# A change to a kernel

A Trainium2 kernel in raw Bass. Each change is traced through the code before it is run; then its result is given, and at the end why.

## The inputs

From the reference program:

~~~python
kernel_name = 'mk_adaln_d1_jaxref_r8_9a4510'
~~~

The reference program's inputs, by name, type and shape:

~~~text
L0_attn_x: float32 [8, 512, 128]
L0_attn_norm_w: float32 [128]
L0_attn_Wq: float32 [64, 128]
L0_attn_Wk: float32 [64, 128]
L0_attn_Wv: float32 [64, 128]
L0_attn_wi_w: float32 [1, 128]
L0_attn_wi_b: float32 [1]
L0_attn_wf_w: float32 [1, 128]
L0_attn_wf_b: float32 [1]
L0_attn_Wo: float32 [64, 128]
L0_attn_bo: float32 [64]
L0_attn_Wout: float32 [128, 64]
L0_ffn_Wr: float32 [128, 8]
L0_ffn_br: float32 [8]
L0_ffn_W1: float32 [8, 128, 256]
L0_ffn_b1: float32 [8, 256]
L0_ffn_W2: float32 [8, 256, 128]
L0_ffn_b2: float32 [8, 128]
L0_c: float32 [8, 128]
L0_wmod: float32 [128, 768]
~~~

## The kernel

This version passes the check below. Parts that the changes do not touch are left out, as marked.

~~~python
import concourse.bass as bass
from concourse import mybir
from contextlib import ExitStack
def adaln_mlstm_moe_kernel(
    nc: bass.Bass,
    x_in: bass.AP,
    norm_w: bass.AP,
    Wq: bass.AP,
    Wk: bass.AP,
    Wv: bass.AP,
    wi_w: bass.AP,
    wi_b: bass.AP,
    wf_w: bass.AP,
    wf_b: bass.AP,
    Wo: bass.AP,
    bo: bass.AP,
    Wout: bass.AP,
    Wr: bass.AP,
    br: bass.AP,
    W1: bass.AP,
    b1: bass.AP,
    W2: bass.AP,
# ... lines 23 to 26 left out
):
# ... lines 28 to 30 left out
    ALU = mybir.AluOpType
    ACT = mybir.ActivationFunctionType
    P = 128
    B, T, D = x_in.shape
    DH = Wq.shape[0]
    E = Wr.shape[1]
    FF = W1.shape[2]
    NT = T // P
    NU = FF // P
    N = E * NU
    LAG = 3
    NMOD = wmod.shape[1] // D
    LN_EPS, RMS_EPS = 1e-5, 1e-6
    SCALE = float(DH) ** -0.5
    FAR = 1e30
    NZ = DH + 2
    NVO = NZ + DH
    NS = DH + 1
    LO, LO2 = 32, 64
    GK = P
    R_C, R_B1, R_WI, R_WF, R_NORM, R_END = 0, B, B + E * NU, B + E * NU + 1, B + E * NU + 2, B + E * NU + 3
    WIDTH = [T - P * j for j in range(NT)]
    START = [sum(WIDTH[:j]) for j in range(NT)]
    NW = sum(WIDTH)
    CONSTS = 8 + E
    POOL_STEPS = (1, 8, 9, 10, 11, 12, 13, 14, 15)
    BEFORE_LAST_STEPS = (1, 8, 12, 13, 15)
    LAST_STEPS = (1, 4, 6, 8, 10, 12)
    WIDE_FILL = {8: 1, 9: 1, 10: 1, 11: 1, 12: 1, 13: 2}
    CHUNKS = ((0, 1), (1, 2), (2, 4), (4, E))
    ctx = ExitStack()
    with ctx:
        def sb(name, shape, dt=fp32):
            return ctx.enter_context(nc.sbuf_tensor(name, shape, dt))
        def sem(name):
            return ctx.enter_context(nc.semaphore(name))
        ident = sb("ident", [P, P])
        ones = sb("ones", [P, P])
        warm = sb("warm", [P, P])
        tri = sb("tri", [P, P])
        far = sb("far", [P, P])
        mean_col = sb("mean_col", [P, 1])
        neg_row = sb("neg_row", [1, T])
        iota_e = sb("iota_e", [P, E])
        minus_half = sb("minus_half", [P, NT])
        mask_e = sb("mask_e", [P, N, E])
        small_rows = sb("small_rows", [R_END, D])
        qk_raw = sb("qk_raw", [2 * DH, D])
        vo_raw = sb("vo_raw", [2 * DH, D])
        wout_raw = sb("wout_raw", [D, DH])
        wmod_sb = sb("wmod_sb", [D, NMOD * D])
        w1_raw = sb("w1_raw", [D, E, FF])
        w2_raw = sb("w2_raw", [P, E, NU, D])
        b2_raw = sb("b2_raw", [GK, D])
        wr_sb = sb("wr_sb", [D, E])
        zb_bc = sb("zb_bc", [P, 2])
        bo_bc = sb("bo_bc", [P, DH])
        br_bc = sb("br_bc", [P, E])
        cols = sb("cols", [P, R_END])
        silu_c = sb("silu_c", [P, B])
        tanh_c = sb("tanh_c", [P, B])
        mods = sb("mods", [P, NMOD, B])
        sign_g = sb("sign_g", [P, 2, B])
        mag_g = sb("mag_g", [P, 2, B])
        wqk = sb("wqk", [D, 2 * DH])
        wvzo = sb("wvzo", [D, NVO])
        woutT = sb("woutT", [DH, D])
        diag_ga = sb("diag_ga", [P, B, D])
        wout_ga = sb("wout_ga", [DH, B, D])
        w1_hi = sb("w1_hi", [D, E, FF], fp32r)
        w1_lo = sb("w1_lo", [D, E, FF], fp32r)
        w2_hi = sb("w2_hi", [P, E, NU, D], fp32r)
        w2_lo = sb("w2_lo", [P, E, NU, D], fp32r)
        neg_b1 = sb("neg_b1", [P, N])
        b1_sel = sb("b1_sel", [P, N, LO2 + E])
        b2_parts3 = sb("b2_parts3", [GK, D], fp32r)
        x_all = sb("x_all", [P, B * T])
        h2_hi = sb("h2_hi", [D, 2 * T], fp32r)
        h2_lo = sb("h2_lo", [D, 2 * T], fp32r)
        gate_rows = sb("gate_rows", [LO2 + E, T])
        gateT = sb("gateT", [GK, 2 * T], fp32r)
        gate_bc = [sb(f"gate_bc{k}", [P, E, T]) for k in range(2)]
        gates_d = nc.dram_tensor("gates_d", [B, E * T], fp32).ap()
        stats = [sb(f"stats{k}", [P, NT, 6]) for k in range(2)]
        mv = [sb(f"mv{k}", [P, NT, 2]) for k in range(2)]
        var_eps = [sb(f"var_eps{k}", [P, NT]) for k in range(2)]
        rstd = [sb(f"rstd{k}", [P, NT]) for k in range(2)]
        xn = [sb(f"xn{k}", [P, NT, D]) for k in range(2)]
        hT = sb("hT", [D, T])
        h_ga = sb("h_ga", [D, T])
        sq = sb("sq", [D, T])
        ms_eps = sb("ms_eps", [P, NT])
        rms = sb("rms", [P, NT])
        rms2 = sb("rms2", [P, NT])
        rms_inv = sb("rms_inv", [P, NT])
        kk = sb("kk", [2 * DH, T], fp32r)
        qq = sb("qq", [2 * DH, T], fp32r)
        qz = sb("qz", [2 * DH, T], fp32r)
        zg = sb("zg", [P, NT, 2])
        zp = sb("zp", [P, NT - 1])
        vs = sb("vs", [P, NT, NS])
        zo = sb("zo", [P, NT, DH])
        th = sb("th", [P, NT, DH])
        a_col = sb("a_col", [P, NT])
        m_row = sb("m_row", [1, T])
        mb = sb("mb", [P, NT, P])
        ew = sb("ew", [P, NW])
        den = sb("den", [P, NT])
        rden = sb("rden", [P, NT])
        uh = sb("uh", [P, NT, DH])
        hh = sb("hh", [P, NT, DH])
        hhT = sb("hhT", [DH, T])
        h2T = sb("h2T", [D, T])
        lg = sb("lg", [P, NT, E])
        mx = sb("mx", [P, NT, 8])
        ix = sb("ix", [P, NT, 8], u32)
        top_d = sb("top_d", [P, NT])
        top_e2 = sb("top_e2", [P, NT])
        top_s = sb("top_s", [P, NT])
        top_g = sb("top_g", [P, 2, NT])
        gate_a = sb("gate_a", [P, NT, E])
        gate_b = sb("gate_b", [P, NT, E])
        gates = sb("gates", [P, NT, LO2 + LO])
        hg = [sb(f"hg{k}", [P, T]) for k in range(4)]
        hg_hi = [sb(f"hg_hi{k}", [P, T], fp32r) for k in range(4)]
        hg_lo = [sb(f"hg_lo{k}", [P, T], fp32r) for k in range(4)]
        y_sb = sb("y_sb", [D, T])
        bank = [ctx.enter_context(nc.psum_tensor(f"bank{k}", [P, 512], fp32)) for k in range(8)]
        up_bank, b2_bank = bank[0:4], bank[4]
        bA, bB, bC = bank[5], bank[6], bank[7]
        s_small = sem("s_small")
# ... lines 162 to 209 left out
        s_kqlo = sem("s_kqlo")
        s_qz = sem("s_qz")
        s_ms = sem("s_ms")
        s_mse = sem("s_mse")
        s_rms = sem("s_rms")
        s_rms2 = sem("s_rms2")
        s_vz = sem("s_vz")
        s_z = sem("s_z")
        s_zp = sem("s_zp")
        s_v = sem("s_v")
        s_zo = sem("s_zo")
        s_th = sem("s_th")
        s_F = sem("s_F")
        s_a = sem("s_a")
        s_aT = sem("s_aT")
        s_M = sem("s_M")
        s_Mb = sem("s_Mb")
        s_mask = sem("s_mask")
        s_E = sem("s_E")
        s_S = sem("s_S")
        s_P = sem("s_P")
        s_pv = sem("s_pv")
        s_den = sem("s_den")
        s_rd = sem("s_rd")
        s_hh = sem("s_hh")
        s_hhT = sem("s_hhT")
        s_hhc = sem("s_hhc")
        s_x1p = sem("s_x1p")
        s_x1 = sem("s_x1")
        s_x2T = sem("s_x2T")
        s_h2 = sem("s_h2")
        s_h2hi = sem("s_h2hi")
        s_h2lo = sem("s_h2lo")
        s_lgp = sem("s_lgp")
        s_lg = sem("s_lg")
        s_mx = sem("s_mx")
        s_ix = sem("s_ix")
        s_td = sem("s_td")
        s_te = sem("s_te")
        s_ts = sem("s_ts")
        s_g1 = sem("s_g1")
        s_g2 = sem("s_g2")
        s_gab2 = sem("s_gab2")
        s_gates = sem("s_gates")
        s_gT = sem("s_gT")
        s_grow = sem("s_grow")
        s_gfirstT = sem("s_gfirstT")
        s_gfirst = sem("s_gfirst")
        s_gst = sem("s_gst")
        s_gbc = [sem(f"s_gbc{k}") for k in range(len(CHUNKS))]
        s_ghi = sem("s_ghi")
        s_glo = sem("s_glo")
        s_up = sem("s_up")
        s_hg = sem("s_hg")
        s_hghi = sem("s_hghi")
        s_lo_dve = sem("s_lo_dve")
        s_lo_pool = sem("s_lo_pool")
        s_dn = sem("s_dn")
        s_ysb = sem("s_ysb")
        s_yT = sem("s_yT")
        s_o = sem("s_o")
        s_out = sem("s_out")
        def vzo(j, start, stop):
            o = j % 2 * NVO
            return (bA, bB)[j // 2][:, o + start:o + stop]
        def gate_bank(start):
            return bank[3] if start else bB
        def y_banks(b):
            return ((bB, 0, T // 2), (bA, T // 2, T)) if b == B - 1 else ((bank[4], 0, T),)
        FIRST_GATE_BANK = {0: bank[4], B - 1: bA}
        block = ctx.enter_context(nc.Block())
        x_v = x_in.rearrange("b (j p) d -> b p j d", p=P)
        out_v = out.rearrange("b (j p) d -> b p j d", p=P)
        def row(ap, b):
            return ap[:, bass.ds(b * T, T)]
        def row2(ap, b):
            return ap[:, b % 2 * T:(b % 2 + 1) * T]
        def bcast(ap, n):
            return ap.unsqueeze(2).to_broadcast([ap.shape[0], ap.shape[1], n])
        def wait_apart(eng, of, value):
            eng.wait_ge(of, value)
        def pool_steps(b):
            return LAST_STEPS if b == B - 1 else BEFORE_LAST_STEPS if b == B - 2 else POOL_STEPS
        def los(b, n, by_pool):
            whole = sum(1 for r in range(b) for m in range(N) if (m in pool_steps(r)) == by_pool)
            return whole + sum(1 for m in range(n + 1) if (m in pool_steps(b)) == by_pool)
        def last_turns(body):
            body(B - 3, True, True, False, lambda n: True)
            body(B - 2, True, False, False, lambda n: True)
            body(B - 1, False, False, False, lambda n: n < N)
        @block.sync
        def _(sp):
            def load_x(b, n, of):
                sp.dma_start(x_all[:, b * T:(b + n) * T].rearrange("p (j d) -> p j d", j=n * NT),
                             x_v[b:b + n].rearrange("b p j d -> p b j d").rearrange("p b j d -> p (b j) d")).then_inc(of, 16)
            sp.dma_start(small_rows[R_C:R_C + B, :], c_in).then_inc(s_small, 16)
            sp.dma_start(small_rows[R_B1:R_WI, :], b1.rearrange("e (u f) -> (e u) f", f=P)).then_inc(s_small, 16)
            sp.dma_start(small_rows[R_WI:R_WF, :], wi_w).then_inc(s_small, 16)
            load_x(0, 1, s_x0)
            sp.dma_start(wout_raw[:, :], Wout).then_inc(s_wqko, 16)
            sp.dma_start(wmod_sb[:, :], wmod).then_inc(s_wmod, 16)
            load_x(1, 1, s_x_row1)
            sp.dma_start(wr_sb[:, :], Wr).then_inc(s_bc, 16)
            sp.dma_start(zb_bc[:, 0:1], wi_b.partition_broadcast(P)).then_inc(s_bc, 16)
            sp.dma_start(zb_bc[:, 1:2], wf_b.partition_broadcast(P)).then_inc(s_bc, 16)
            sp.dma_start(bo_bc[:, :], bo.partition_broadcast(P)).then_inc(s_bc, 16)
            sp.dma_start(br_bc[:, :], br.partition_broadcast(P)).then_inc(s_bc, 16)
            sp.dma_start(w1_raw[:, :, :], W1.rearrange("e h f -> h e f")).then_inc(s_w1, 16)
            sp.dma_start(w2_raw[:, :, :, :].rearrange("f e u h -> f (e u) h"),
                         W2.rearrange("e (u f) h -> f (e u) h", f=P)).then_inc(s_w2, 16)
            sp.dma_start(b2_raw[0:E, :], b2).then_inc(s_b2, 16)
            sp.dma_start(b2_raw[LO:LO + E, :], b2).then_inc(s_b2, 16)
            sp.dma_start(b2_raw[LO2:LO2 + E, :], b2).then_inc(s_b2, 16)
            load_x(2, B - 2, s_x_rest)
            def gates_out(b):
                sp.wait_ge(s_grow, b + 1)
                sp.dma_start(gates_d[b].rearrange("(e t) -> e t", e=E), gate_rows[0:E, :]).then_inc(s_gst, 16)
                if b >= 2:
                    sp.wait_ge(s_hg, (b - 1) * N)
                sp.wait_ge(s_gst, 16 * (b + 1))
                for k, (lo, hi) in enumerate(CHUNKS):
                    if k == 0 and b in FIRST_GATE_BANK:
                        continue
                    sp.dma_start(gate_bc[b % 2][:, lo:hi, :].rearrange("p e t -> p (e t)"),
                                 gates_d[b, lo * T:hi * T].partition_broadcast(P)).then_inc(s_gbc[k], 16)
            gates_out(0)
            for b in range(B):
                if b + 1 < B:
                    gates_out(b + 1)
                halves = y_banks(b)
                for k, (bank_, c0, c1) in enumerate(halves):
                    sp.wait_ge(s_o, b + 1 + k)
                    sp.dma_start(out_v[b, :, c0 // P:c1 // P, :],
                                 row(x_all, b)[:, c0:c1].rearrange("p (j d) -> p j d", d=D)).then_inc(s_out, 16)
            sp.wait_ge(s_out, 16 * (B + 1))
        @block.gpsimd
        def _(pool):
            g = nc.gpsimd
            pool.dma_start(vo_raw[0:DH, :], Wv).then_inc(s_wvo, 16)
            pool.dma_start(vo_raw[DH:2 * DH, :], Wo).then_inc(s_wvo, 16)
            g.memset(ident[:, :], 0.0).then_inc(s_pool, 1)
            g.memset(tri[:, :], 1.0).then_inc(s_pool, 1)
            g.memset(far[:, :], 0.0).then_inc(s_pool, 1)
            g.memset(minus_half[:, :], -0.5).then_inc(s_const, 1)
            g.memset(qz[0:DH, :].bitcast(fp32), 0.0).then_inc(s_const, 1)
            pool.wait_ge(s_pool, 3)
            g.affine_select(out=ident[:, :], in_=ident[:, :], compare_op=ALU.not_equal, fill=1.0, base=0,
                            pattern=[[-1, P]], channel_multiplier=1).then_inc(s_const, 1)
            g.memset(ones[:, :], 1.0).then_inc(s_const, 1)
            g.memset(mean_col[:, :], 1.0 / D).then_inc(s_const, 1)
            g.memset(neg_row[:, :], -3e38).then_inc(s_const, 1)
            for e in range(E):
                g.memset(iota_e[:, e:e + 1], float(e)).then_inc(s_const, 1)
            g.affine_select(out=tri[:, :], in_=tri[:, :], compare_op=ALU.is_ge, fill=0.0, base=0,
                            pattern=[[1, P]], channel_multiplier=-1).then_inc(s_const, 1)
            g.affine_select(out=far[:, :], in_=far[:, :], compare_op=ALU.is_ge, fill=FAR, base=0,
                            pattern=[[1, P]], channel_multiplier=-1).then_inc(s_const, 1)
            pool.wait_ge(s_const, CONSTS)
            def norm(k, b, first=False):
                wait_apart(pool, s_mv[k], b + 1)
                g.tensor_scalar(var_eps[k][:, :], mv[k][:, :, 1], LN_EPS, None, ALU.add).then_inc(s_ve[k], 1)
                if k == 0 and not first:
                    wait_apart(pool, s_xT, b)
                g.tensor_tensor(xn[k][:, :, :], row(x_all, b).rearrange("p (j d) -> p j d", j=NT),
                                bcast(mv[k][:, :, 0], D), ALU.subtract).then_inc(s_xc[k], 1)
                pool.wait_ge(s_ve[k], b + 1)
                g.tensor_tensor(rstd[k][:, :], var_eps[k][:, :], minus_half[:, :], ALU.pow).then_inc(s_rs[k], 1)
                pool.wait_ge(s_xc[k], b + 1)
                wait_apart(pool, s_rs[k], b + 1)
                g.tensor_tensor(xn[k][:, :, :], xn[k][:, :, :], bcast(rstd[k][:, :], D), ALU.mult).then_inc(s_xn[k], 1)
            def body(b, end, start, ahead, live, opening=False):
                m1, m2 = b + 1, b + 2
                for t in range(LAG, N + LAG):
                    if t == 7 and end:
                        norm(1, m1)
                    if t == 8 and start:
                        pool.wait_ge(s_mse, m2 + 1)
                        g.tensor_tensor(rms[:, :], ms_eps[:, :], minus_half[:, :], ALU.pow).then_inc(s_rms, 1)
                    if t == (11 if opening else 9 if b == -2 else 5) and ahead:
                        norm(0, b + 3)
                    if t == 10 and end:
# ... lines 391 to 401 left out
            g.affine_select(out=mask_e[:, :, :], in_=mask_e[:, :, :], compare_op=ALU.not_equal, fill=1.0, base=0,
                            pattern=[[1, E], [0, NU], [-1, E]], channel_multiplier=0).then_inc(s_mask0, 1)
            body(-2, False, True, True, lambda n: False)
            body(-1, True, True, True, lambda n: n >= N, opening=True)
# ... lines 406 to 409 left out
        def _(act):
            a = nc.scalar
            act.dma_start(small_rows[R_WF:R_NORM, :], wf_w).then_inc(s_small, 16)
            act.dma_start(small_rows[R_NORM:R_END, :], norm_w.rearrange("(a n) -> a n", a=1)).then_inc(s_small, 16)
            act.dma_start(qk_raw[0:DH, :], Wq).then_inc(s_wqko, 16)
            act.dma_start(qk_raw[DH:2 * DH, :], Wk).then_inc(s_wqko, 16)
            act.wait_ge(s_cols, 1)
            a.activation(tanh_c[:, :], cols[:, R_C:R_C + B], ACT.Tanh, scale=0.5).then_inc(s_tanhc, 1)
            act.wait_ge(s_mods, 1)
            def weights(p, j):
                last = a.activation(ew[:, START[j]:START[j] + P], mb[:, j, :], ACT.Exp, bias=a_col[:, j:j + 1], scale=-1.0)
                if j < NT - 1:
                    last = a.activation(ew[:, START[j] + P:START[j] + WIDTH[j]], bB[:, P * (j + 1):T],
                                        ACT.Exp, bias=a_col[:, j:j + 1], scale=-1.0)
                last.then_inc(s_E, 1)
            def body(b, end, start, ahead, live, weights_hi=False, opening=False):
                m1, m2 = b + 1, b + 2
                for t in range(LAG, N + LAG):
                    if t == 10 and end:
                        a.activation(row2(h2_hi, m1), bC[:, :], ACT.Identity, bias=mods[:, 3, bass.ds(m1, 1)],
                                     scale=mods[:, 4, bass.ds(m1, 1)]).then_inc(s_h2hi, 1)
                    if t == 7 and start:
                        act.wait_ge(s_qk, m2 + 1)
                        a.activation(kk[DH:2 * DH, :], bB[DH:2 * DH, :], ACT.Copy)
                        a.activation(qq[0:DH, :], bB[0:DH, :], ACT.Copy).then_inc(s_qkT, 1)
                        act.wait_ge(s_qkT, m2 + 1)
                        a.activation(qz[DH:2 * DH, :], qq[0:DH, :], ACT.Copy).then_inc(s_qz, 1)
                    if live(t - 1):
                        k = (t - 1) % 4
                        act.wait_ge(s_hg, b * N + t)
                        a.activation(hg_hi[k][:, :], hg[k][:, :], ACT.Copy).then_inc(s_hghi, 1)
                    if t == N and (opening or b == B - 2):
                        act.wait_ge(s_gfirstT, sorted(FIRST_GATE_BANK).index(m1) + 1)
                        a.activation(gate_bc[m1 % 2][:, 0, :], FIRST_GATE_BANK[m1][:, :], ACT.Copy).then_inc(s_gfirst, 1)
                    if weights_hi and t == 7:
                        act.wait_ge(s_w1, 16)
                        a.activation(w1_hi[:, :, :], w1_raw[:, :, :], ACT.Copy).then_inc(s_whi, 1)
                        act.wait_ge(s_w2, 16)
                        a.activation(w2_hi[:, :, :, :], w2_raw[:, :, :, :], ACT.Copy).then_inc(s_whi, 1)
                    if t == 4 and end:
                        act.wait_ge(s_hhT, m1 + 1)
                        a.activation(hhT[:, :], bB[0:DH, :], ACT.Copy).then_inc(s_hhc, 1)
                    if t == 5 and start:
                        act.wait_ge(s_xT, m2 + 1)
                        a.activation(hT[:, :], bA[:, :], ACT.Identity, bias=mods[:, 0, bass.ds(m2, 1)],
                                     scale=mods[:, 1, bass.ds(m2, 1)]).then_inc(s_hT, 1)
                    if t == 6 and start:
                        a.activation(sq[:, :], bA[:, :], ACT.Square, bias=mods[:, 0, bass.ds(m2, 1)],
                                     scale=mods[:, 1, bass.ds(m2, 1)]).then_inc(s_sq, 1)
                    if t == 8 and start:
                        if m2 == 0:
                            act.wait_ge(s_dve0, 3)
                        a.activation(h_ga[:, :], hT[:, :], ACT.Copy, scale=mods[:, 2, bass.ds(m2, 1)]).then_inc(s_hga, 1)
                    if t == 9 and end:
                        act.wait_ge(s_x2T, m1 + 1)
                        a.activation(h2T[:, :], bC[:, :], ACT.Identity, bias=mods[:, 3, bass.ds(m1, 1)],
                                     scale=mods[:, 4, bass.ds(m1, 1)]).then_inc(s_h2, 1)
                    if t == 10 and start:
                        act.wait_ge(s_zo, m2 + 1)
                        a.activation(th[:, :, :], zo[:, :, :], ACT.Tanh, scale=0.5).then_inc(s_th, 1)
                    if t == 12 and end:
                        act.wait_ge(s_td, m1 + 1)
                        a.activation(top_e2[:, :], top_d[:, :], ACT.Exp).then_inc(s_te, 1)
                    if t == (N - 2 if start else N - 3) and end:
                        act.wait_ge(s_gT, m1 + 1)
                        if m1 >= 1:
                            act.wait_ge(s_gst, 16 * m1)
                            act.wait_ge(s_glo, m1)
                        a.activation(gate_rows[:, :], gate_bank(start)[0:LO2 + E, :], ACT.Copy).then_inc(s_grow, 1)
                    if start and t in (14, 15, 16):
                        if t == 14:
                            act.wait_ge(s_mask, m2 + 1)
                        if t == 16:
                            weights(m2, 3)
                        weights(m2, t - 14)
                    if t == (N if opening else N - 1) and end:
                        act.wait_ge(s_grow, m1 + 1)
                        a.activation(row2(gateT, m1)[0:LO2 + E, :], gate_rows[:, :], ACT.Copy).then_inc(s_ghi, 1)
                if live(N - 1):
                    for k, (y, c0, c1) in enumerate(y_banks(b)):
                        act.wait_ge(s_dn, b * N + N + k)
                        a.activation(y_sb[:, c0:c1], y[:, c0:c1], ACT.Copy, scale=mods[:, 5, bass.ds(b, 1)]).then_inc(s_ysb, 1)
            body(-2, False, True, True, lambda n: False, weights_hi=True)
            body(-1, True, True, True, lambda n: n >= N, opening=True)
            for b in range(B - 3):
                body(b, True, True, True, lambda n: True)
            last_turns(body)
        @block.vector
        def _(dve):
            v = nc.vector
            def norm_stats(k, b):
                for j in range(NT):
                    last = v.bn_stats(stats[k][:, j, :], x_all[:, bass.ds(b * T + j * P, P)])
                last.then_inc(s_st[k], 1)
            def norm_aggr(k, b):
                wait_apart(dve, s_st[k], b + 1)
                for j in range(NT):
                    last = v.bn_aggr(mv[k][:, j, :], stats[k][:, j, :])
                last.then_inc(s_mv[k], 1)
            v.memset(warm[:, :], 0.0).then_inc(s_warm, 1)
            v.memset(gates[:, :, :], 0.0).then_inc(s_gz, 1)
            v.memset(gateT[:, :].bitcast(fp32), 0.0).then_inc(s_zero, 1)
            dve.wait_ge(s_colsT, 1)
            v.tensor_copy(cols[:, :], bank[0][:, 0:R_END]).then_inc(s_cols, 1)
            dve.wait_ge(s_tanhc, 1)
            v.scalar_tensor_tensor(silu_c[:, :], tanh_c[:, :], 1.0, cols[:, R_C:R_C + B], ALU.add, ALU.mult).then_inc(s_silu, 1)
            dve.wait_ge(s_x0, 16)
            norm_stats(0, 0)
            norm_aggr(0, 0)
            dve.wait_ge(s_wT, 1)
            nw = cols[:, R_NORM:R_NORM + 1]
            v.tensor_scalar(wqk[:, :], bank[1][:, 0:2 * DH], nw, SCALE, ALU.mult, ALU.mult)
            v.tensor_scalar(wvzo[:, 0:DH], bank[2][:, 0:DH], nw, None, ALU.mult)
            v.tensor_scalar(wvzo[:, DH:NZ], cols[:, R_WI:R_WF + 1], nw, None, ALU.mult)
            v.tensor_scalar(wvzo[:, NZ:NVO], bank[2][:, DH:2 * DH], nw, None, ALU.mult)
# ... lines 525 to 530 left out
            last.then_inc(s_mods, 1)
            for n, m in enumerate((2, 5)):
                v.tensor_scalar(sign_g[:, n, :], md[:, m, :], 0.0, 1.0, ALU.is_ge, ALU.mult)
                v.tensor_scalar(mods[:, m, :], md[:, m, :], 0.5, 0.25, ALU.mult, ALU.max)
# ... lines 535 to 544 left out
            def row_diag():
                dve.wait_ge(s_dve0, 3)
                v.tensor_tensor(diag_ga[:, :, :], ident[:, :].unsqueeze(1).to_broadcast([P, B, D]),
                                bcast(mods[:, 2, :], D), ALU.mult).then_inc(s_diag, 1)
            def row_weights():
                dve.wait_ge(s_gab, 2)
                for n in range(2):
                    v.scalar_tensor_tensor(wout_ga[:, 4 * n:4 * n + 4, :],
                                           bank[n][0:DH, :].rearrange("p (b d) -> p b d", b=4), 0.5,
                                           woutT[:, :].unsqueeze(1).to_broadcast([DH, 4, D]),
                                           ALU.mult, ALU.mult).then_inc(s_wga, 1)
            def b1_parts():
                dve.wait_ge(s_mask0, 3)
                v.tensor_scalar(neg_b1[:, :], cols[:, R_B1:R_WI], -1.0, None, ALU.mult)
                for o in (0, LO, LO2):
                    last = v.tensor_tensor(b1_sel[:, :, o:o + E], mask_e[:, :, :], bcast(cols[:, R_B1:R_WI], E), ALU.mult)
                last.then_inc(s_b1, 1)
            def b2_sums():
                dve.wait_ge(s_b2w, 1)
                dve.wait_ge(s_b2, 48)
                for o in (0, LO, LO2):
                    last = v.tensor_tensor(b2_raw[o:o + E, :], b2_raw[o:o + E, :], b2_bank[o:o + E, 0:D], ALU.add)
                last.then_inc(s_b2s, 1)
            def b2_split():
                v.memset(b2_parts3[:, :].bitcast(fp32), 0.0).then_inc(s_b2z, 1)
                dve.wait_ge(s_b2z, 1)
                dve.wait_ge(s_b2s, 1)
                for o in (0, LO, LO2):
                    last = v.tensor_copy(b2_parts3[o:o + E, :], b2_raw[o:o + E, :])
                last.then_inc(s_b2h, 1)
                dve.wait_ge(s_b2h, 1)
                v.tensor_tensor(b2_parts3[LO2:LO2 + E, :], b2_raw[LO2:LO2 + E, :], b2_parts3[LO2:LO2 + E, :].bitcast(fp32),
                                ALU.subtract).then_inc(s_b2l, 1)
            def weights_lo(n, q):
                raw, hi, lo = ((w1_raw, w1_hi, w1_lo), (w2_raw, w2_hi, w2_lo))[n]
                dve.wait_ge(s_whi, n + 1)
                v.tensor_tensor(lo[:, 2 * q:2 * q + 2], raw[:, 2 * q:2 * q + 2], hi[:, 2 * q:2 * q + 2].bitcast(fp32),
                                ALU.subtract).then_inc(s_wlo, 1)
            def scores_times_weights(m, j):
                src = (bC[:, 0:T], bA[:, 0:WIDTH[1]], bC[:, 0:WIDTH[2]], bA[:, WIDTH[1]:T])[j]
                dve.wait_ge(s_E, m * NT + (1, 2, 4, 3)[j])
                dve.wait_ge(s_S, m * NT + (1, 3, 4, 3)[j])
                w = ew[:, START[j]:START[j] + WIDTH[j]]
                v.tensor_tensor(w, w, src, ALU.mult).then_inc(s_P, 1)
            def out_rows(b):
                for k, (y, c0, c1) in enumerate(y_banks(b)):
                    dve.wait_ge(s_yT, b + 1 + k)
                    x_row = row(x_all, b)[:, c0:c1]
                    src = bank[4] if k else bC
                    v.tensor_tensor(x_row, x_row, src[:, 0:c1 - c0], ALU.add).then_inc(s_o, 1)
            def body(b, end, start, ahead, live, first=False, opening=False):
                m1, m2 = b + 1, b + 2
                def middle(t):
                    if end:
# ... lines 599 to 604 left out
                        if t == 11:
                            dve.wait_ge(s_lgp, m1 + 1)
                            v.tensor_tensor(lg[:, :, :], bC[:, 0:NT * E].rearrange("p (j e) -> p j e", j=NT),
                                            br_bc[:, :].unsqueeze(1).to_broadcast([P, NT, E]), ALU.add).then_inc(s_lg, 1)
                        if t == 12:
                            dve.wait_ge(s_mx, m1 + 1)
# ... lines 611 to 614 left out
                        if t == 13:
                            dve.wait_ge(s_te, m1 + 1)
                            v.tensor_scalar(top_s[:, :], top_e2[:, :], 1.0, None, ALU.add).then_inc(s_ts, 1)
                            dve.wait_ge(s_ix, m1 + 1)
                            v.tensor_tensor(gate_a[:, :, :], iota_b, ix[:, :, 0:1].to_broadcast([P, NT, E]), ALU.is_equal)
                            v.tensor_tensor(gate_b[:, :, :], iota_b, ix[:, :, 1:2].to_broadcast([P, NT, E]), ALU.is_equal)
                    if start:
                        if t == 7:
# ... lines 623 to 632 left out
                def after(t):
                    if end:
# ... lines 635 to 637 left out
                        if t == 5:
                            dve.wait_ge(s_x1p, m1 + 1)
                            v.tensor_tensor(row(x_all, m1), row(x_all, m1), bC[:, :], ALU.add).then_inc(s_x1, 1)
                        if t == (6 if start else 5):
                            if not start:
                                wait_apart(dve, s_x1, m1 + 1)
# ... lines 644 to 653 left out
                    if end and t == 13:
# ... lines 655 to 659 left out
                        dve.wait_ge(s_gab2, m1 + 1)
                        v.tensor_tensor(gates3, gate_a[:, :, :].unsqueeze(2).to_broadcast([P, NT, 3, E]),
                                        gate_b[:, :, :].unsqueeze(2).to_broadcast([P, NT, 3, E]), ALU.add).then_inc(s_gates, 1)
                    if start:
                        if t == 7:
# ... lines 665 to 668 left out
                            for j in range(NT):
                                last = v.scalar_tensor_tensor(zo[:, j, :], vzo(j, NZ, NVO), rms[:, j:j + 1],
                                                              bo_bc[:, :], ALU.mult, ALU.add)
                            last.then_inc(s_zo, 1)
                            dve.wait_ge(s_vz, m2 + 1)
                            for j in range(NT):
                                last = v.scalar_tensor_tensor(zg[:, j, :], vzo(j, DH, NZ), rms[:, j:j + 1],
                                                              zb_bc[:, :], ALU.mult, ALU.add)
                            last.then_inc(s_z, 1)
                            wait_apart(dve, s_z, m2 + 1)
                            v.tensor_tensor_scan(zp[:, :], ones[:, 0:NT - 1], zg[:, 0:NT - 1, 1], 0.0, ALU.mult, ALU.add).then_inc(s_zp, 1)
                            dve.wait_ge(s_rms2, m2 + 1)
                            for h in range(2):
                                last = v.tensor_tensor(vs[:, 2 * h:2 * h + 2, 0:DH], vz[h][:, :, 0:DH],
                                                       bcast(rms2[:, 2 * h:2 * h + 2], DH), ALU.mult)
                            last.then_inc(s_v, 1)
                        if t == 11:
                            dve.wait_ge(s_F, m2 + 1)
                            v.tensor_tensor(a_col[:, :], zg[:, :, 0], bA[:, F0:F0 + NT], ALU.subtract).then_inc(s_a, 1)
                        if t == (13 if opening else 12):
                            dve.wait_ge(s_aT, m2 + 1)
                            v.tensor_tensor_scan(m_row[0:1, :], bA[0:1, :], neg_row[0:1, :], -3e38, ALU.max, ALU.max).then_inc(s_M, 1)
                        if t == 13:
                            dve.wait_ge(s_Mb, m2 + 1)
                            v.tensor_tensor(mb[:, :, :], bB[:, :].rearrange("p (j t) -> p j t", j=NT),
                                            far[:, :].unsqueeze(1).to_broadcast([P, NT, P]), ALU.add).then_inc(s_mask, 1)
                        if t in (14, 15):
                            scores_times_weights(m2, t - 14)
                        if t == 16 and not opening:
                            scores_times_weights(m2, 3)
                            scores_times_weights(m2, 2)
                    if ahead and t == 4:
                        dve.wait_ge(s_xn[0], b + 3)
                        norm_aggr(0, b + 3)
                for t in range(LAG, N + LAG):
                    if b == B - 1 and t == LAG + 1:
                        out_rows(b - 1)
                    if opening and t == N:
                        scores_times_weights(m2, 3)
                        scores_times_weights(m2, 2)
                    if live(t):
                        n, k = t % N, t % 4
                        own = b if t < N else b + 1
                        if n < NU and own in FIRST_GATE_BANK:
                            dve.wait_ge(s_gfirst, sorted(FIRST_GATE_BANK).index(own) + 1)
                        elif n == 0:
                            dve.wait_ge(s_gbc[0], 16 * own)
                        elif n in [NU * lo for lo, hi in CHUNKS]:
                            dve.wait_ge(s_gbc[[NU * lo for lo, hi in CHUNKS].index(n)], 16 * (own + 1))
                        dve.wait_ge(s_up, b * N + (t + 1))
                        v.scalar_tensor_tensor(hg[k][:, :], up_bank[n % 4][:, :], neg_b1[:, n:n + 1],
                                               gate_bc[own % 2][:, n // NU, :], ALU.max, ALU.mult).then_inc(s_hg, 1)
                    if t == N + 1 and end:
                        dve.wait_ge(s_ghi, m1 + 1)
                        v.tensor_tensor(row2(gateT, m1)[LO:LO + E, :], gate_rows[LO:LO + E, :],
                                        row2(gateT, m1)[LO:LO + E, :].bitcast(fp32), ALU.subtract).then_inc(s_glo, 1)
                    if start or t not in (12, 13):
                        middle(t)
                    if live(t - 1) and (t - 1) % N not in pool_steps(b):
                        k = (t - 1) % 4
                        dve.wait_ge(s_hghi, b * N + t)
                        v.tensor_tensor(hg_lo[k][:, :], hg[k][:, :], hg_hi[k][:, :].bitcast(fp32), ALU.subtract).then_inc(s_lo_dve, 1)
                    if start or t not in (12, 13):
                        after(t)
                    if end and not start and t == 11:
                        for later in (12, 13):
                            middle(later)
                            after(later)
                    if first and t == 6:
                        row_diag()
                    if first and t == 12:
                        row_weights()
                    if first and t == 8:
                        b1_parts()
                    if first and t in (10, 11, 13, 17):
                        weights_lo(0, (10, 11, 13, 17).index(t))
                    if opening and t in (4, 6):
                        weights_lo(1, t - 4)
                        weights_lo(1, t - 3)
                    if opening and t == 6:
                        b2_sums()
                    if opening and t == 10:
                        b2_split()
                if start:
                    dve.wait_ge(s_pv, m2 + 1)
                    v.tensor_tensor(den[:, :], pv[:, :, DH], rms_inv[:, :], ALU.max).then_inc(s_den, 1)
                    dve.wait_ge(s_th, m2 + 1)
                    v.scalar_tensor_tensor(uh[:, :, :], th[:, :, :], 1.0, pv[:, :, 0:DH], ALU.add, ALU.mult)
                    dve.wait_ge(s_den, m2 * 2 + 1)
                    v.scalar_tensor_tensor(den[:, :], pv[:, :, DH], -1.0, den[:, :], ALU.mult, ALU.max).then_inc(s_den, 1)
                if live(N - 1) and b != B - 2:
                    out_rows(b)
            F0 = 8
            gates3 = gates[:, :, :].rearrange("p j (c w) -> p j c w", c=3)[:, :, :, 0:E]
            pv = bA[:, 0:NT * NS].rearrange("p (j n) -> p j n", j=NT)
            vz = [k[:, 0:2 * NVO].rearrange("p (j n) -> p j n", j=2) for k in (bA, bB)]
            iota_b = iota_e[:, :].unsqueeze(1).to_broadcast([P, NT, E])
            dve.wait_ge(s_bc, 80)
            dve.wait_ge(s_x_row1, 16)
# ... lines 768 to 774 left out
        def _(pe):
            t_ = nc.tensor
            def warm_up(n):
                for _ in range(n):
                    t_.matmul(bank[6][:, 0:P], warm[:, :], warm[:, :], start=True, stop=True)
# ... lines 780 to 798 left out
            def row_weights(n):
                pe.wait_ge(s_diag, 1)
                t_.matmul(bank[n][:, :], ones[:, :], diag_ga[:, 4 * n:4 * n + 4, :].rearrange("p b d -> p (b d)"),
                          start=True, stop=True).then_inc(s_gab, 1)
            def scores(j, dst):
                t_.matmul(dst, kk[:, j * P:(j + 1) * P], qq[:, j * P:T], start=True, stop=False)
                t_.matmul(dst, kk[:, j * P:(j + 1) * P], qz[:, j * P:T], start=False, stop=True).then_inc(s_S, 1)
            def chain(b, end, start, t):
# ... lines 807 to 847 left out
                if start:
                    if t == 11:
# ... lines 850 to 852 left out
                        F = bA[:, F0:F0 + NT]
# ... lines 854 to 882 left out
            def keep_busy(n):
                for _ in range(n):
                    t_.matmul(bank[3][:, 0:P], ident[:, :], ones[:, :], start=True, stop=True)
            def keep_busy_wide(n):
                for _ in range(n):
                    t_.matmul(bank[3][:, :], ident[:, :], w1_raw[:, 0:2, :].rearrange("p e f -> p (e f)"), start=True, stop=True)
            def b2_products(n0, n1):
                pe.wait_ge(s_b1, 1)
                pe.wait_ge(s_w2, 16)
                for n in range(n0, n1):
                    last = t_.matmul(b2_bank[0:LO2 + E, 0:D], b1_sel[:, n, :], w2_raw[:, n // NU, n % NU, :],
                                     start=n == 0, stop=n == N - 1)
                if n1 == N:
                    last.then_inc(s_b2w, 1)
            def first_gates(b):
                pe.wait_ge(s_grow, b + 1)
                t_.matmul(FIRST_GATE_BANK[b][:, :], ones[0:1, :], gate_rows[0:1, :], start=True, stop=True).then_inc(s_gfirstT, 1)
            def y_transposes(b):
                for k, (y, c0, c1) in enumerate(y_banks(b)):
                    pe.wait_ge(s_ysb, b + 1 + k)
                    dst = bank[4] if k else bC
                    for c in range(c0, c1, P):
                        last = t_.transpose(dst[:, c - c0:c - c0 + P], y_sb[:, c:c + P], ident[:, :])
                    last.then_inc(s_yT, 1)
            def body(b, end, start, ahead, live, first=False, opening=False):
                for t in range(LAG, N + LAG):
                    if b == B - 2 and t == N - 1:
                        first_gates(B - 1)
                    if first and t > LAG or opening and LAG < t < 8:
                        keep_busy(2)
                    if opening and t == 8:
# ... lines 914 to 920 left out
                    if live(t):
                        n = t % N
                        e, u = divmod(n, NU)
                        own = b if t < N else b + 1
                        if opening and t == N:
                            pe.wait_ge(s_wlo, 4)
                            pe.wait_ge(s_h2lo, 1)
                        if t == N and not opening:
                            pe.wait_ge(s_h2lo, own + 1)
                        if b * N + t >= 4:
                            pe.wait_ge(s_hg, b * N + (t - 3))
                        if t == N - 1 and end and start:
                            pe.wait_ge(s_grow, b + 2)
                        w_hi, w_lo = (w[:, e, u * P:(u + 1) * P] for w in (w1_hi, w1_lo))
                        hx, hl, dst = row2(h2_hi, own), row2(h2_lo, own), up_bank[n % 4][:, :]
                        t_.matmul(dst, w_hi, hx, start=True, stop=False)
                        t_.matmul(dst, w_lo, hx, start=False, stop=False)
                        t_.matmul(dst, w_hi, hl, start=False, stop=True).then_inc(s_up, 1)
                    if live(t - LAG):
                        n, k = (t - LAG) % N, (t - LAG) % 4
                        e, u = divmod(n, NU)
                        w_hi, w_lo = w2_hi[:, e, u, :], w2_lo[:, e, u, :]
                        if b == 0 and n == 0:
# ... lines 944 to 946 left out
                        if n == 0 and b in FIRST_GATE_BANK:
                            pe.wait_ge(s_gfirst, sorted(FIRST_GATE_BANK).index(b) + 1)
                        for part, (y, c0, c1) in enumerate(y_banks(b)):
                            t_.matmul(y[:, c0:c1], w_hi, hg_hi[k][:, c0:c1], start=n == 0, stop=False)
                            t_.matmul(y[:, c0:c1], w_lo, hg_hi[k][:, c0:c1], start=False, stop=False)
# ... lines 952 to 954 left out
                            if n in pool_steps(b):
                                pe.wait_ge(s_lo_pool, los(b, n, True))
                            else:
                                pe.wait_ge(s_lo_dve, los(b, n, False))
                            last = t_.matmul(y[:, c0:c1], w_hi, hg_lo[k][:, c0:c1], start=False, stop=n == N - 1)
                            if part == 0 or n == N - 1:
                                last.then_inc(s_dn, 1)
                    if t == (N - 3 if opening or not start else N - 2) and end:
                        if opening:
                            keep_busy_wide(WIDE_FILL[t])
# ... lines 965 to 1003 left out
_INS = ["L0_attn_x", "L0_attn_norm_w", "L0_attn_Wq", "L0_attn_Wk", "L0_attn_Wv", "L0_attn_wi_w", "L0_attn_wi_b",
        "L0_attn_wf_w", "L0_attn_wf_b", "L0_attn_Wo", "L0_attn_bo", "L0_attn_Wout", "L0_ffn_Wr", "L0_ffn_br",
        "L0_ffn_W1", "L0_ffn_b1", "L0_ffn_W2", "L0_ffn_b2", "L0_c", "L0_wmod"]
def kernel(**inputs):
# ... lines 1008 to 1013 left out
    for name in _INS:
        a = _np.ascontiguousarray(inputs[name])
        arrays[f"in_{name}_dram"] = a
        args.append(nc.dram_tensor(f"in_{name}_dram", a.shape, _mybir.dt.from_np(a.dtype), kind="ExternalInput").ap())
    shape = inputs["L0_attn_x"].shape
    args.append(nc.dram_tensor("out_0_dram", shape, _mybir.dt.float32, kind="ExternalOutput").ap())
# ... lines 1020 to 1023 left out
~~~

## The check

Each version is built for the chip and then run in the instruction-level simulator with its race detector on. The run must end, and the outputs must be finite and agree with the reference within bounds. A version can fail by a data race, a semaphore race, a deadlock, NaN or inf, wrong values, a read of memory that it has not written, or a refusal by the build. The simulator fills memory that was never written with NaN and refuses most reads of bytes that still belong to an earlier tile.

## Change 1, to the kernel above

~~~diff
--- before.py
+++ after.py
@@ -322,16 +322,14 @@
             sp.dma_start(b2_raw[LO2:LO2 + E, :], b2).then_inc(s_b2, 16)
             load_x(2, B - 2, s_x_rest)
             def gates_out(b):
-                sp.wait_ge(s_grow, b + 1)
-                sp.dma_start(gates_d[b].rearrange("(e t) -> e t", e=E), gate_rows[0:E, :]).then_inc(s_gst, 16)
                 if b >= 2:
                     sp.wait_ge(s_hg, (b - 1) * N)
-                sp.wait_ge(s_gst, 16 * (b + 1))
+                sp.wait_ge(s_grow, b + 1)
                 for k, (lo, hi) in enumerate(CHUNKS):
                     if k == 0 and b in FIRST_GATE_BANK:
                         continue
-                    sp.dma_start(gate_bc[b % 2][:, lo:hi, :].rearrange("p e t -> p (e t)"),
-                                 gates_d[b, lo * T:hi * T].partition_broadcast(P)).then_inc(s_gbc[k], 16)
+                    for e in range(lo, hi):
+                        sp.dma_start(gate_bc[b % 2][:, e, :], gate_rows[e:e + 1, :].to_broadcast([P, T])).then_inc(s_gbc[k], 16)
             gates_out(0)
             for b in range(B):
                 if b + 1 < B:
~~~

### Trace

1. The diff has one hunk, in `gates_out(b)` on the sync queue.
 - Removed: the first `sp.wait_ge(s_grow, b + 1)`, the store of `gate_rows[0:E, :]` to `gates_d[b]` with `.then_inc(s_gst, 16)`, and `sp.wait_ge(s_gst, 16 * (b + 1))`.
 - Added: `sp.wait_ge(s_grow, b + 1)` after the `s_hg` wait.
 - Changed: one DMA per chunk, read from DRAM, becomes one DMA per expert `e`. Its source is `gate_rows[e:e + 1, :].to_broadcast([P, T])`, its destination is `gate_bc[b % 2][:, e, :]`, and each does `.then_inc(s_gbc[k], 16)`.

2. Sizes. `bank[n]` takes `diag_ga[:, 4 * n:4 * n + 4, :]`, and two calls cover B, so B = 8. `w1_raw[:, 0:2, :]` fills 512 columns, so FF = 256 and NU = 2. `POOL_STEPS` ends at 15 and N = E * NU = 16, so E = 8. CHUNKS is (0,1), (1,2), (2,4), (4,8).

3. Does the source exist before it is read? ACT writes `gate_rows[:, :]` and increments `s_grow`, and the moved wait `s_grow >= b + 1` precedes every new DMA. The read after write for row 0 closes there. Shapes agree: [1, T] broadcast to [128, T] against [P, T]. The DMA page permits a source that repeats. For a partition step of 0 on an SBUF source, the Trainium skill does not say more. The dim 0 rule of exactly one row is stated for compute engines, so a refusal stays a small possibility.

4. Count `s_gbc` for row 0. k = 0 is skipped because 0 is in `FIRST_GATE_BANK`. k = 1 issues one DMA, total 16. k = 2 issues e = 2 and e = 3, total 32. k = 3 issues e = 4 to 7, total 64. Formerly each total was 16 per row.

5. Who waits on them? DVE: `dve.wait_ge(s_gbc[[NU * lo for lo, hi in CHUNKS].index(n)], 16 * (own + 1))`. For own = 0 and n = 4 this is `s_gbc[2] >= 16`. For n = 8 it is `s_gbc[3] >= 16`. The n = 2 wait is still exact. The wait at n = 4 has two unordered DMAs feeding it, with nothing between their issues.

6. Could queue order make the first 16 belong to e = 2? The Trainium skill's DMA page states that completion is not FIFO per issuing engine, and that two DMAs in flight on one semaphore can fill each other's counts. Each posts up to sixteen separate +1 increments, so 16 can be a mixture of e = 2 and e = 3. The wait can therefore be met by different increments. The data behind it is exposed too: n = 4, 5 read `gate_bc[0][:, 2, :]`, and n = 6, 7 read expert 3 with no further `s_gbc` wait. The same holds for experts 4 to 7 after n = 8.

7. Is there another path that orders them? Other printed waits that group several DMAs ask for the full total (`s_bc` 80, `s_b2` 48). Here DVE has no wait for 32 or 64, and the removed `s_gst` wait does not cover the loads. `s_up` comes from PE, which does not wait on `s_gbc` in the printed lines. The suspicion stands, at `body(0)` t = 4 on DVE.

8. What depended on `s_gst`? ACT: `if m1 >= 1: act.wait_ge(s_gst, 16 * m1)`. For b = -1, m1 = 0 and no wait is made. For b = 0, t = N - 2 = 14, m1 = 1, ACT needs `s_gst >= 16`. The only printed increment was the deleted store. Unless a left-out line increments it, ACT stops there. Then `s_grow` never reaches 2, sync stays in `gates_out(1)`, and PE and DVE starve.

9. Does the hang precede the race? ACT's blocked wait is at t = 14 of body(0). The DVE wait of step 5 is at t = 4, and that of k = 3 at t = 8. ACT at t = 14 first needs `s_hg` for step 13 through `act.wait_ge(s_hg, b * N + t)`, so DVE has already passed both weak waits.

10. The overwrite of `gate_rows` for row 1 while loads of row 0 read it would be a further question, because the `s_gst` guard no longer covers those reads. ACT never reaches that write, so it is not the first fault. The reuse of `gate_bc[b % 2]` keeps `s_hg >= (b - 1) * N`, which closes it for b >= 2.

11. Forecast ranking. The semaphore race on `s_gbc[2]` is structural and is met first, at DVE step n = 4 of row 0. The deadlock on `s_gst` follows at ACT's t = 14, and would be the result if the detector lets the shared increments pass. A build refusal of the broadcast source is a small third. The version is expected to fail as a semaphore race.

Verdict before the run: it fails with a semaphore race (chance of passing: 2 in 100).

### Result

The version was refused by the build.

~~~text
ValueError: Cannot broadcast partition dimension for SBTensorHandle or PSumTensorHandle
  line 1018, in kernel: adaln_mlstm_moe_kernel(nc, *args)
  line 300, in adaln_mlstm_moe_kernel: @block.sync
  line 333, in _: gates_out(0)
  line 332, in gates_out: sp.dma_start(gate_bc[b % 2][:, e, :], gate_rows[e:e + 1, :].to_broadcast([P, T])).then_inc(s_gbc[k], 16)
~~~

## Why change 1 failed

Another version passed the same check. Against the failing version:

~~~diff
--- before.py
+++ after.py
@@ -110,7 +110,6 @@
         gate_rows = sb("gate_rows", [LO2 + E, T])
         gateT = sb("gateT", [GK, 2 * T], fp32r)
         gate_bc = [sb(f"gate_bc{k}", [P, E, T]) for k in range(2)]
-        gates_d = nc.dram_tensor("gates_d", [B, E * T], fp32).ap()
         stats = [sb(f"stats{k}", [P, NT, 6]) for k in range(2)]
         mv = [sb(f"mv{k}", [P, NT, 2]) for k in range(2)]
         var_eps = [sb(f"var_eps{k}", [P, NT]) for k in range(2)]
@@ -255,7 +254,6 @@
         s_grow = sem("s_grow")
         s_gfirstT = sem("s_gfirstT")
         s_gfirst = sem("s_gfirst")
-        s_gst = sem("s_gst")
         s_gbc = [sem(f"s_gbc{k}") for k in range(len(CHUNKS))]
         s_ghi = sem("s_ghi")
         s_glo = sem("s_glo")
@@ -329,7 +327,7 @@
                     if k == 0 and b in FIRST_GATE_BANK:
                         continue
                     for e in range(lo, hi):
-                        sp.dma_start(gate_bc[b % 2][:, e, :], gate_rows[e:e + 1, :].to_broadcast([P, T])).then_inc(s_gbc[k], 16)
+                        sp.dma_start(gate_bc[b % 2][:, e, :], gate_rows[e:e + 1, :].unsqueeze(1).to_broadcast([1, P, T])).then_inc(s_gbc[k], 16)
             gates_out(0)
             for b in range(B):
                 if b + 1 < B:
@@ -471,7 +469,9 @@
                     if t == (N - 2 if start else N - 3) and end:
                         act.wait_ge(s_gT, m1 + 1)
                         if m1 >= 1:
-                            act.wait_ge(s_gst, 16 * m1)
+                            for c, (lo, hi) in enumerate(CHUNKS):
+                                if c or m1 > 1:
+                                    act.wait_ge(s_gbc[c], 16 * (hi - lo) * (m1 if c else m1 - 1))
                             act.wait_ge(s_glo, m1)
                         a.activation(gate_rows[:, :], gate_bank(start)[0:LO2 + E, :], ACT.Copy).then_inc(s_grow, 1)
                     if start and t in (14, 15, 16):
@@ -712,7 +712,8 @@
                         elif n == 0:
                             dve.wait_ge(s_gbc[0], 16 * own)
                         elif n in [NU * lo for lo, hi in CHUNKS]:
-                            dve.wait_ge(s_gbc[[NU * lo for lo, hi in CHUNKS].index(n)], 16 * (own + 1))
+                            c = [NU * lo for lo, hi in CHUNKS].index(n)
+                            dve.wait_ge(s_gbc[c], 16 * (CHUNKS[c][1] - CHUNKS[c][0]) * (own + 1))
                         dve.wait_ge(s_up, b * N + (t + 1))
                         v.scalar_tensor_tensor(hg[k][:, :], up_bank[n % 4][:, :], neg_b1[:, n:n + 1],
                                                gate_bc[own % 2][:, n // NU, :], ALU.max, ALU.mult).then_inc(s_hg, 1)
~~~

The message decides the case: `Cannot broadcast partition dimension for SBTensorHandle or PSumTensorHandle`. `gate_rows` comes from `sb(...)`, so dim 0 of `gate_rows[e:e + 1, :]` is its partition dimension. `.to_broadcast([P, T])` asks for that dimension of size 1 to become P = 128. The old source, `gates_d[b, lo * T:hi * T].partition_broadcast(P)`, was in DRAM, where there is no partition dimension.

The traceback names `gates_out(0)`. There k = 0 is skipped because 0 is in `FIRST_GATE_BANK`, so the first call to raise is k = 1, e = 1. It raises while the sync block is being traced, before the act, vector and tensor blocks are traced, so no wait or count is evaluated.

The repair writes `gate_rows[e:e + 1, :].unsqueeze(1).to_broadcast([1, P, T])`. Dim 0 stays at one partition and the repeat moves to a free dimension, which cures the refusal. The skill pages fit this: an SBUF operand takes its partitions from dim 0, and a DMA source may repeat. They do not state the builder's refusal itself.

On a chip. The build refuses this version, so no program exists and nothing reaches a chip.

The trace in hindsight. Step 3 went wrong. It wrote "Shapes agree: [1, T] broadcast to [128, T] against [P, T]" and let a source that may repeat stand for one that may repeat across partitions. It left "a refusal stays a small possibility", and step 11 ranked that third, although a refusal precedes every run.

The printed code gave a hint: `bcast` keeps `ap.shape[0]`, the other printed on-chip `to_broadcast` calls keep dim 0, `partition_broadcast` is applied to DRAM sources, and `first_gates` spreads a row with a matmul against `ones[0:1, :]`.

Steps 4 to 6 recount correctly: `s_gbc[2]` gains 32 and `s_gbc[3]` gains 64 per row against waits of 16. Step 8 holds too: the passing version deletes `s_gst` entirely. Both faults are real in the code but not run. The passing version has neither: DVE waits for `16 * (CHUNKS[c][1] - CHUNKS[c][0]) * (own + 1)`, and ACT waits on `s_gbc` before it overwrites `gate_rows`, which also settles step 10.

To carry over. When a DMA's broadcast source moves from DRAM to SBUF, check which dimension is repeated before tracing semaphores: this builder refuses `to_broadcast` on the partition dimension, while a repeat in a free dimension behind a partition dimension of 1 passed.
